# Finer-grained waits on weights and activations, and per-unit release of weight slots, in the row-wise products on the tensor engine

A Trainium2 kernel in raw Bass, reviewed for correctness before it was run.

## The reference

~~~python
import numpy as np
import jax
import jax.numpy as jnp
def _softmax(x, axis=-1):
    return jax.nn.softmax(x, axis=axis)
def _gelu(x):
    return jax.nn.gelu(x, approximate=True)
def _silu(x):
    return jax.nn.silu(x)
def _sigmoid(x):
    return jax.nn.sigmoid(x)
def _layernorm(x, axis=-1, eps=1e-05):
    m = jnp.mean(x, axis=axis, keepdims=True)
    v = jnp.var(x, axis=axis, keepdims=True)
    return (x - m) / jnp.sqrt(v + eps)
def _scatter_add(tgt, idx, src, axis=0):
    return tgt.at[idx].add(src)
def _segment_sum(src, seg, n):
    return jax.ops.segment_sum(src, seg, n)
kernel_name = 'mk_gnn_ffn_d1_gnn_r8_d0979a'
def setup_inputs(seed: int=0):
    np.random.seed(seed)
    _w = jnp.asarray
    def _rec_inputs():
        import jax
        import jax.numpy as jnp
        _gk = jax.random.key(seed)
        x = -8.776e-05 + 1 * jax.random.normal(jax.random.fold_in(_gk, 1), (1250, 512), jnp.float32)
        _s = jax.random.randint(jax.random.fold_in(_gk, 2), (20000,), 0, 1250, jnp.int32)
        _d = jax.random.randint(jax.random.fold_in(_gk, 3), (20000,), 0, 1250, jnp.int32)
        _loop = jnp.arange(1250, dtype=jnp.int32)
        src = jnp.concatenate([_s, _d, _loop])
        dst = jnp.concatenate([_d, _s, _loop])
        _o = jnp.argsort(dst, stable=True)
        src = src[_o]
        dst = dst[_o]
        return (x, src, dst)
    x, src, dst = _rec_inputs()
    def _L0_gnn_setup():
        import jax, jax.numpy as jnp
        import numpy as np
        N_NODES = 1250
        D_IN = 512
        D_HID = 512
        D_OUT = 512
        N_EDGES = 20000
        def sage_conv(x, edge_index, W_l, b_l, W_r):
            src, dst = (edge_index[0], edge_index[1])
            msgs = x[src]
            agg = jax.ops.segment_sum(msgs, dst, num_segments=x.shape[0])
            cnt = jax.ops.segment_sum(jnp.ones((msgs.shape[0],), x.dtype), dst, num_segments=x.shape[0])
            agg = agg / jnp.maximum(cnt, 1.0)[:, None]
            return agg @ W_l.T + b_l + x @ W_r.T
        key = jax.random.key(seed)
        ks = jax.random.split(key, 8)
        s = lambda d: 1.0 / np.sqrt(d)
        x = jax.random.normal(ks[0], (N_NODES, D_IN), dtype=jnp.float32)
        edge_index = jax.random.randint(ks[1], (2, N_EDGES), 0, N_NODES, dtype=jnp.int64)
        W1_l = jax.random.uniform(ks[2], (D_HID, D_IN), jnp.float32, -s(D_IN), s(D_IN))
        b1 = jax.random.uniform(ks[3], (D_HID,), jnp.float32, -s(D_IN), s(D_IN))
        W1_r = jax.random.uniform(ks[4], (D_HID, D_IN), jnp.float32, -s(D_IN), s(D_IN))
        W2_l = jax.random.uniform(ks[5], (D_OUT, D_HID), jnp.float32, -s(D_HID), s(D_HID))
        b2 = jax.random.uniform(ks[6], (D_OUT,), jnp.float32, -s(D_HID), s(D_HID))
        W2_r = jax.random.uniform(ks[7], (D_OUT, D_HID), jnp.float32, -s(D_HID), s(D_HID))
        return {'x': x, 'edge_index': edge_index, 'W1_l': W1_l, 'b1': b1, 'W1_r': W1_r, 'W2_l': W2_l, 'b2': b2, 'W2_r': W2_r}
    _L0_gnn_all = _L0_gnn_setup()
    _L0_gnn_in = {k: v for k, v in _L0_gnn_all.items() if k in ('W1_l', 'b1', 'W1_r', 'W2_l', 'b2', 'W2_r')}
    del _L0_gnn_all
    def _L0_ffn_setup():
        import jax, jax.numpy as jnp
        import numpy as np
        D = 512
        H = 8
        K = 4
        HD = D // H
        def _ln(x, w, b, eps=1e-05):
            m = x.mean(-1, keepdims=True)
            v = ((x - m) ** 2).mean(-1, keepdims=True)
            return (x - m) / jnp.sqrt(v + eps) * w + b
        def _spatial_experts(xn, idx, in_w, in_b, out_w, out_b):
            W = in_w[idx]
            qkv = jnp.einsum('btd,bed->bte', xn, W) + in_b[idx][:, None, :]
            q, k, v = jnp.split(qkv, 3, axis=-1)
            B, T, _ = xn.shape
            q = q.reshape(B, T, H, HD) * HD ** (-0.5)
            k = k.reshape(B, T, H, HD)
            v = v.reshape(B, T, H, HD)
            att = jax.nn.softmax(jnp.einsum('bthd,bshd->bhts', q, k), axis=-1)
            o = jnp.einsum('bhts,bshd->bthd', att, v).reshape(B, T, D)
            return jnp.einsum('btd,bod->bto', o, out_w[idx]) + out_b[idx][:, None, :]
        def _temporal_experts(xt, idx, qw, qb, kw, kb, vw, vb, pw, pb):
            B, T, _ = xt.shape
            q = (jnp.einsum('btd,bod->bto', xt, qw[idx]) + qb[idx][:, None, :]).reshape(B, T, H, HD)
            k = (jnp.einsum('btd,bod->bto', xt, kw[idx]) + kb[idx][:, None, :]).reshape(B, T, H, HD)
            v = (jnp.einsum('btd,bod->bto', xt, vw[idx]) + vb[idx][:, None, :]).reshape(B, T, H, HD)
            logits = jnp.einsum('bthd,bshd->bhts', q, k) * HD ** (-0.5)
            causal = jnp.tril(jnp.ones((T, T), dtype=bool))
            logits = jnp.where(causal, logits, -jnp.inf)
            att = jax.nn.softmax(logits, axis=-1)
            o = jnp.einsum('bhts,bshd->bthd', att, v).reshape(B, T, D)
            o = jnp.einsum('btd,bod->bto', o, pw[idx]) + pb[idx][:, None, :]
            return xt + o
        def _cross_mha(q_in, kv_in, in_w, in_b, out_w, out_b):
            B, T, _ = q_in.shape
            S = kv_in.shape[1]
            Wq, Wk, Wv = (in_w[:D], in_w[D:2 * D], in_w[2 * D:])
            bq, bk, bv = (in_b[:D], in_b[D:2 * D], in_b[2 * D:])
            q = (q_in @ Wq.T + bq).reshape(B, T, H, HD) * HD ** (-0.5)
            k = (kv_in @ Wk.T + bk).reshape(B, S, H, HD)
            v = (kv_in @ Wv.T + bv).reshape(B, S, H, HD)
            att = jax.nn.softmax(jnp.einsum('bthd,bshd->bhts', q, k), axis=-1)
            o = jnp.einsum('bhts,bshd->bthd', att, v).reshape(B, T, D)
            return o @ out_w.T + out_b
        key = jax.random.key(seed)
        ks = iter(jax.random.split(key, 40))
        B, T = (256, 64)
        p = lambda *shape: jax.random.normal(next(ks), shape, dtype=jnp.float32) * 0.02
        inp = {'x': jax.random.normal(next(ks), (B, T, D), dtype=jnp.float32), 'router_w1': p(128, D), 'router_b1': jnp.zeros((128,), jnp.float32), 'router_w2': p(2 * K, 128), 'router_b2': jnp.zeros((2 * K,), jnp.float32), 'norm_s_w': jnp.ones((D,), jnp.float32), 'norm_s_b': jnp.zeros((D,), jnp.float32), 'norm_t_w': jnp.ones((D,), jnp.float32), 'norm_t_b': jnp.zeros((D,), jnp.float32), 'sp_in_w': p(K, 3 * D, D), 'sp_in_b': jnp.zeros((K, 3 * D), jnp.float32), 'sp_out_w': p(K, D, D), 'sp_out_b': jnp.zeros((K, D), jnp.float32), 'tq_w': p(K, D, D), 'tq_b': jnp.zeros((K, D), jnp.float32), 'tk_w': p(K, D, D), 'tk_b': jnp.zeros((K, D), jnp.float32), 'tv_w': p(K, D, D), 'tv_b': jnp.zeros((K, D), jnp.float32), 'tp_w': p(K, D, D), 'tp_b': jnp.zeros((K, D), jnp.float32), 'cross_in_w': p(3 * D, D), 'cross_in_b': jnp.zeros((3 * D,), jnp.float32), 'cross_out_w': p(D, D), 'cross_out_b': jnp.zeros((D,), jnp.float32), 'norm_mlp_w': jnp.ones((D,), jnp.float32), 'norm_mlp_b': jnp.zeros((D,), jnp.float32), 'mlp_w1': p(4 * D, D), 'mlp_b1': jnp.zeros((4 * D,), jnp.float32), 'mlp_w2': p(D, 4 * D), 'mlp_b2': jnp.zeros((D,), jnp.float32)}
        return inp
    _L0_ffn_all = _L0_ffn_setup()
    _L0_ffn_in = {k: v for k, v in _L0_ffn_all.items() if k in ('router_w1', 'router_b1', 'router_w2', 'router_b2', 'norm_s_w', 'norm_s_b', 'norm_t_w', 'norm_t_b', 'sp_in_w', 'sp_in_b', 'sp_out_w', 'sp_out_b', 'tq_w', 'tq_b', 'tk_w', 'tk_b', 'tv_w', 'tv_b', 'tp_w', 'tp_b', 'cross_in_w', 'cross_in_b', 'cross_out_w', 'cross_out_b', 'norm_mlp_w', 'norm_mlp_b', 'mlp_w1', 'mlp_b1', 'mlp_w2', 'mlp_b2')}
    del _L0_ffn_all
    return {'x': x, 'src': src, 'dst': dst, 'L0_gnn_W1_l': _L0_gnn_in['W1_l'], 'L0_gnn_b1': _L0_gnn_in['b1'], 'L0_gnn_W1_r': _L0_gnn_in['W1_r'], 'L0_gnn_W2_l': _L0_gnn_in['W2_l'], 'L0_gnn_b2': _L0_gnn_in['b2'], 'L0_gnn_W2_r': _L0_gnn_in['W2_r'], 'L0_ffn_router_w1': _L0_ffn_in['router_w1'], 'L0_ffn_router_b1': _L0_ffn_in['router_b1'], 'L0_ffn_router_w2': _L0_ffn_in['router_w2'], 'L0_ffn_router_b2': _L0_ffn_in['router_b2'], 'L0_ffn_norm_s_w': _L0_ffn_in['norm_s_w'], 'L0_ffn_norm_s_b': _L0_ffn_in['norm_s_b'], 'L0_ffn_norm_t_w': _L0_ffn_in['norm_t_w'], 'L0_ffn_norm_t_b': _L0_ffn_in['norm_t_b'], 'L0_ffn_sp_in_w': _L0_ffn_in['sp_in_w'], 'L0_ffn_sp_in_b': _L0_ffn_in['sp_in_b'], 'L0_ffn_sp_out_w': _L0_ffn_in['sp_out_w'], 'L0_ffn_sp_out_b': _L0_ffn_in['sp_out_b'], 'L0_ffn_tq_w': _L0_ffn_in['tq_w'], 'L0_ffn_tq_b': _L0_ffn_in['tq_b'], 'L0_ffn_tk_w': _L0_ffn_in['tk_w'], 'L0_ffn_tk_b': _L0_ffn_in['tk_b'], 'L0_ffn_tv_w': _L0_ffn_in['tv_w'], 'L0_ffn_tv_b': _L0_ffn_in['tv_b'], 'L0_ffn_tp_w': _L0_ffn_in['tp_w'], 'L0_ffn_tp_b': _L0_ffn_in['tp_b'], 'L0_ffn_cross_in_w': _L0_ffn_in['cross_in_w'], 'L0_ffn_cross_in_b': _L0_ffn_in['cross_in_b'], 'L0_ffn_cross_out_w': _L0_ffn_in['cross_out_w'], 'L0_ffn_cross_out_b': _L0_ffn_in['cross_out_b'], 'L0_ffn_norm_mlp_w': _L0_ffn_in['norm_mlp_w'], 'L0_ffn_norm_mlp_b': _L0_ffn_in['norm_mlp_b'], 'L0_ffn_mlp_w1': _L0_ffn_in['mlp_w1'], 'L0_ffn_mlp_b1': _L0_ffn_in['mlp_b1'], 'L0_ffn_mlp_w2': _L0_ffn_in['mlp_w2'], 'L0_ffn_mlp_b2': _L0_ffn_in['mlp_b2']}
def reference(x, src, dst, L0_gnn_W1_l, L0_gnn_b1, L0_gnn_W1_r, L0_gnn_W2_l, L0_gnn_b2, L0_gnn_W2_r, L0_ffn_router_w1, L0_ffn_router_b1, L0_ffn_router_w2, L0_ffn_router_b2, L0_ffn_norm_s_w, L0_ffn_norm_s_b, L0_ffn_norm_t_w, L0_ffn_norm_t_b, L0_ffn_sp_in_w, L0_ffn_sp_in_b, L0_ffn_sp_out_w, L0_ffn_sp_out_b, L0_ffn_tq_w, L0_ffn_tq_b, L0_ffn_tk_w, L0_ffn_tk_b, L0_ffn_tv_w, L0_ffn_tv_b, L0_ffn_tp_w, L0_ffn_tp_b, L0_ffn_cross_in_w, L0_ffn_cross_in_b, L0_ffn_cross_out_w, L0_ffn_cross_out_b, L0_ffn_norm_mlp_w, L0_ffn_norm_mlp_b, L0_ffn_mlp_w1, L0_ffn_mlp_b1, L0_ffn_mlp_w2, L0_ffn_mlp_b2):
    import jax
    import jax.numpy as jnp
    def _L0_gnn_ref(x, edge_index, W1_l, b1, W1_r, W2_l, b2, W2_r):
        import jax, jax.numpy as jnp
        import numpy as np
        N_NODES = 1250
        D_IN = 512
        D_HID = 512
        D_OUT = 512
        N_EDGES = 20000
        def sage_conv(x, edge_index, W_l, b_l, W_r):
            src, dst = (edge_index[0], edge_index[1])
            msgs = x[src]
            agg = jax.ops.segment_sum(msgs, dst, num_segments=x.shape[0])
            cnt = jax.ops.segment_sum(jnp.ones((msgs.shape[0],), x.dtype), dst, num_segments=x.shape[0])
            agg = agg / jnp.maximum(cnt, 1.0)[:, None]
            return agg @ W_l.T + b_l + x @ W_r.T
        h = jax.nn.relu(sage_conv(x, edge_index, W1_l, b1, W1_r))
        return sage_conv(h, edge_index, W2_l, b2, W2_r)
    def _L0_ffn_ref(x, router_w1, router_b1, router_w2, router_b2, norm_s_w, norm_s_b, norm_t_w, norm_t_b, sp_in_w, sp_in_b, sp_out_w, sp_out_b, tq_w, tq_b, tk_w, tk_b, tv_w, tv_b, tp_w, tp_b, cross_in_w, cross_in_b, cross_out_w, cross_out_b, norm_mlp_w, norm_mlp_b, mlp_w1, mlp_b1, mlp_w2, mlp_b2):
        import jax, jax.numpy as jnp
        import numpy as np
        D = 512
        H = 8
        K = 4
        HD = D // H
        def _ln(x, w, b, eps=1e-05):
            m = x.mean(-1, keepdims=True)
            v = ((x - m) ** 2).mean(-1, keepdims=True)
            return (x - m) / jnp.sqrt(v + eps) * w + b
        def _spatial_experts(xn, idx, in_w, in_b, out_w, out_b):
            W = in_w[idx]
            qkv = jnp.einsum('btd,bed->bte', xn, W) + in_b[idx][:, None, :]
            q, k, v = jnp.split(qkv, 3, axis=-1)
            B, T, _ = xn.shape
            q = q.reshape(B, T, H, HD) * HD ** (-0.5)
            k = k.reshape(B, T, H, HD)
            v = v.reshape(B, T, H, HD)
            att = jax.nn.softmax(jnp.einsum('bthd,bshd->bhts', q, k), axis=-1)
            o = jnp.einsum('bhts,bshd->bthd', att, v).reshape(B, T, D)
            return jnp.einsum('btd,bod->bto', o, out_w[idx]) + out_b[idx][:, None, :]
        def _temporal_experts(xt, idx, qw, qb, kw, kb, vw, vb, pw, pb):
            B, T, _ = xt.shape
            q = (jnp.einsum('btd,bod->bto', xt, qw[idx]) + qb[idx][:, None, :]).reshape(B, T, H, HD)
            k = (jnp.einsum('btd,bod->bto', xt, kw[idx]) + kb[idx][:, None, :]).reshape(B, T, H, HD)
            v = (jnp.einsum('btd,bod->bto', xt, vw[idx]) + vb[idx][:, None, :]).reshape(B, T, H, HD)
            logits = jnp.einsum('bthd,bshd->bhts', q, k) * HD ** (-0.5)
            causal = jnp.tril(jnp.ones((T, T), dtype=bool))
            logits = jnp.where(causal, logits, -jnp.inf)
            att = jax.nn.softmax(logits, axis=-1)
            o = jnp.einsum('bhts,bshd->bthd', att, v).reshape(B, T, D)
            o = jnp.einsum('btd,bod->bto', o, pw[idx]) + pb[idx][:, None, :]
            return xt + o
        def _cross_mha(q_in, kv_in, in_w, in_b, out_w, out_b):
            B, T, _ = q_in.shape
            S = kv_in.shape[1]
            Wq, Wk, Wv = (in_w[:D], in_w[D:2 * D], in_w[2 * D:])
            bq, bk, bv = (in_b[:D], in_b[D:2 * D], in_b[2 * D:])
            q = (q_in @ Wq.T + bq).reshape(B, T, H, HD) * HD ** (-0.5)
            k = (kv_in @ Wk.T + bk).reshape(B, S, H, HD)
            v = (kv_in @ Wv.T + bv).reshape(B, S, H, HD)
            att = jax.nn.softmax(jnp.einsum('bthd,bshd->bhts', q, k), axis=-1)
            o = jnp.einsum('bhts,bshd->bthd', att, v).reshape(B, T, D)
            return o @ out_w.T + out_b
        pooled = x.mean(axis=1)
        h = jax.nn.gelu(pooled @ router_w1.T + router_b1, approximate=False)
        route = jax.nn.softmax(h @ router_w2.T + router_b2, axis=-1)
        idx_s = jnp.argmax(route[:, :K], axis=-1)
        idx_t = jnp.argmax(route[:, K:], axis=-1)
        xn = _ln(x, norm_s_w, norm_s_b)
        spatial_out = _spatial_experts(xn, idx_s, sp_in_w, sp_in_b, sp_out_w, sp_out_b)
        xt = _ln(x, norm_t_w, norm_t_b)
        temporal_out = _temporal_experts(xt, idx_t, tq_w, tq_b, tk_w, tk_b, tv_w, tv_b, tp_w, tp_b)
        fused = _cross_mha(spatial_out, temporal_out, cross_in_w, cross_in_b, cross_out_w, cross_out_b)
        x = x + fused
        h2 = _ln(x, norm_mlp_w, norm_mlp_b)
        x = x + (jax.nn.gelu(h2 @ mlp_w1.T + mlp_b1, approximate=False) @ mlp_w2.T + mlp_b2)
        return x
    edge_index = jnp.stack([src, dst])
    x = x + _L0_gnn_ref(_layernorm(x, axis=-1), edge_index, L0_gnn_W1_l, L0_gnn_b1, L0_gnn_W1_r, L0_gnn_W2_l, L0_gnn_b2, L0_gnn_W2_r)
    x = x + _L0_ffn_ref(_layernorm(x, axis=-1)[None], L0_ffn_router_w1, L0_ffn_router_b1, L0_ffn_router_w2, L0_ffn_router_b2, L0_ffn_norm_s_w, L0_ffn_norm_s_b, L0_ffn_norm_t_w, L0_ffn_norm_t_b, L0_ffn_sp_in_w, L0_ffn_sp_in_b, L0_ffn_sp_out_w, L0_ffn_sp_out_b, L0_ffn_tq_w, L0_ffn_tq_b, L0_ffn_tk_w, L0_ffn_tk_b, L0_ffn_tv_w, L0_ffn_tv_b, L0_ffn_tp_w, L0_ffn_tp_b, L0_ffn_cross_in_w, L0_ffn_cross_in_b, L0_ffn_cross_out_w, L0_ffn_cross_out_b, L0_ffn_norm_mlp_w, L0_ffn_norm_mlp_b, L0_ffn_mlp_w1, L0_ffn_mlp_b1, L0_ffn_mlp_w2, L0_ffn_mlp_b2)[0]
    return x
_drawn_inputs = setup_inputs
def setup_inputs(seed=0):
    import zlib
    import numpy as np
    out = dict(_drawn_inputs(seed))
    spreads = {'L0_ffn_router_b1': (0.0, 0.1),
     'L0_ffn_router_b2': (0.0, 0.46),
     'L0_ffn_norm_s_w': (1.0, 0.6),
     'L0_ffn_norm_s_b': (0.0, 0.8),
     'L0_ffn_norm_t_w': (1.0, 0.6),
     'L0_ffn_norm_t_b': (0.0, 0.764),
     'L0_ffn_sp_in_b': (0.0, 0.8),
     'L0_ffn_sp_out_b': (0.0, 0.8),
     'L0_ffn_tq_b': (0.0, 0.8),
     'L0_ffn_tk_b': (0.0, 2.0),
     'L0_ffn_tv_b': (0.0, 0.8),
     'L0_ffn_tp_b': (0.0, 0.786),
     'L0_ffn_cross_in_b': (0.0, 0.357),
     'L0_ffn_cross_out_b': (0.0, 0.377),
     'L0_ffn_norm_mlp_w': (1.0, 0.6),
     'L0_ffn_norm_mlp_b': (0.0, 0.658),
     'L0_ffn_mlp_b1': (0.0, 0.295),
     'L0_ffn_mlp_b2': (0.0, 0.371)}
    factors = {'L0_gnn_b1': 4.895,
     'L0_ffn_router_w1': 4.81,
     'L0_ffn_router_w2': 4.81,
     'L0_ffn_sp_in_w': 8.0,
     'L0_ffn_sp_out_w': 8.0,
     'L0_ffn_tq_w': 8.0,
     'L0_ffn_tk_w': 8.0,
     'L0_ffn_tv_w': 8.0,
     'L0_ffn_tp_w': 8.0}
    for name, (base, spread) in spreads.items():
        noise = np.random.default_rng([zlib.crc32(name.encode()), seed]).standard_normal(out[name].shape)
        drawn = base * np.exp(spread * noise) if base else spread * noise
        out[name] = jnp.asarray(drawn.astype(out[name].dtype))
    for name, factor in factors.items():
        out[name] = (out[name] * factor).astype(out[name].dtype)
    return out
~~~

## The kernel before

This version passed the check below.

Parts that the change does not touch are left out, as marked.

~~~python
from collections import namedtuple
from contextlib import ExitStack
import concourse.bass as bass
from concourse import mybir
F32 = mybir.dt.float32
F32R = mybir.dt.float32r
BF16 = mybir.dt.bfloat16
I32 = mybir.dt.int32
ALU = mybir.AluOpType
ACT = mybir.ActivationFunctionType
AX = mybir.AxisListType
ds = bass.ds
T, D, H, HD, NEXP = 1250, 512, 8, 64, 4
P = 125
NT = T // P
KC = D // 128
E = 41250
EC = E // P
EQ, EJ = 110, 3
WD = 25
NW = T // WD
WK = WD * NT
EPS = 1e-5
SCALE = float(HD) ** -0.5
BANK = 512
CHUNKS = [(0, 512), (512, 512), (1024, 226)]
EG = 4
EP = -(-EC // EG) * EG
EA = 2
RING = 2
SEG = 5
HG = NT // 2
NQ = 4
ORDER = ["g1l", "g1r", "g2l", "g2r", "qs", "ks", "vs", "us", "qc", "qt", "kt", "vt", "ut", "kc", "vc", "uc"]
UNIT = {n: 4 * i for i, n in enumerate(ORDER)}
# ... lines 36 to 40 left out
ROWB = dict(g1=0, g2=1, vs=2, vt=2 + NEXP, vc=2 + 2 * NEXP, uc=3 + 2 * NEXP, m2=4 + 2 * NEXP)
# ... lines 42 to 81 left out
def gnn_ffn_program(nc, x, src, dst, weights, qkv_bias, out_bias, row_bias, ln_cols, mlp_b1,
                    router_w1, router_w2, router_b1, router_b2, out):
    with ExitStack() as ctx:
        def sb(name, shape, dt=F32):
            return ctx.enter_context(nc.sbuf_tensor(name, shape, dt))
        def sem(name):
            return ctx.enter_context(nc.semaphore(name))
        F = sb("F", [128, 22620])
        R = sb("R", [128, 22740], F32R)
# ... lines 91 to 93 left out
        TB = sb("TB", [128, 3, 512])
# ... lines 95 to 119 left out
        ps = ctx.enter_context(nc.psum_tensor("ps", [128, 8, BANK], F32))
# ... lines 121 to 124 left out
        def cols(a):
            return a.rearrange("p (k t) -> p k t", k=KC)
        AT = F[:, 0:12500].rearrange("p (h d) -> p h d", h=NT)
        RW = rows(F[:, 12500:17620])
        ZT = cols(F[:, 17620:22620])
# ... lines 130 to 152 left out
        QK = F[:, 0:10000].rearrange("p (j m t) -> p j m t", j=2, m=KC)
        V = rows(F[:, 10000:15120])
        XR = cols(F[:, 10000:15000])
        PB = F[:, 15120:17620].rearrange("p (b t) -> p b t", b=2)
        ACC = rows(F[:, 0:5120])
        XL = rows(F[:, 4880:10000])
        YL = V
# ... lines 160 to 164 left out
        mask = TB[0:P, 0, 256:256 + P]
        X0 = (cols(R[:, 0:5000]), cols(R[:, 5000:10000]))
        X1 = (cols(R[:, 10000:15000]), cols(R[:, 15000:20000]))
        Y = (rows(R[:, 10000:15120]), rows(R[:, 15120:20240]))
        AS = [[R[0:P, 20240 + 1250 * p + 625 * h:20240 + 1250 * p + 625 * h + 625]
               .rearrange("p (c d) -> p c d", c=5) for h in range(2)] for p in range(2)]
        HB = 10080
        QSH = [R[:, HB:HB + 1250], R[:, HB + 1250:HB + 2500]]
        QSL = [R[:, HB + 2500:HB + 3750], R[:, HB + 3750:HB + 5000]]
        KS = [R[:, HB + 5000:HB + 6250], R[:, HB + 6250:HB + 7500]]
        VS = [R[0:P, HB + 7500 + 1280 * b:HB + 8780 + 1280 * b].rearrange("p (c n) -> p c n", c=NT) for b in range(2)]
        KT = R[:, HB + 10060:HB + 10060 + 1250]
        PT = [R[0:P, 5040 * p:5040 * p + 5040]
              .rearrange("p (g c s t) -> p g c s t", g=2, c=NT, s=2) for p in range(2)]
        mm_d = nc.dram_tensor("mm_d", [2, EC], F32, kind="Internal").ap()
        x1_d = nc.dram_tensor("x1_d", [NT, P, D], F32, kind="Internal").ap()
        zt_d = nc.dram_tensor("zt_d", [128, KC, T], F32, kind="Internal").ap()
        xt_d = nc.dram_tensor("xt_d", [128, KC, T], F32, kind="Internal").ap()
        qc_d = nc.dram_tensor("qc_d", [128, KC, T], F32, kind="Internal").ap()
        def groups_of(eng, w):
# ... lines 185 to 188 left out
            return first, end
        const_ok, small_in, w_split, w_used = (sem(n) for n in ("const_ok", "small_in", "w_split", "w_used"))
        w_in = [sem("w_in0"), sem("w_in1")]
        ln_names = "src0 src1 var std nrm tr ev lk"
# ... lines 193 to 195 left out
        sp = {n: Sems(sem, "cut_" + n, names) for n, names in
              dict(x="hi lo", h="hi lo", s="val hi lo", os="hi lo", t="val hi lo st0 st1", ot="hi lo", oc="hi lo",
                   m="hi lo").items()}
        pj = {n: Sems(sem, "prod_" + n, names) for n, names in
              dict(g="ps a v", qk="a", v="ps v", u="a v t", uc="ps v", m1="a v t", m2="ps a v").items()}
        A = Sems(sem, "att", "qin0 qin1 cut scores negmax exp tr hi lo pv diag bc bot post lk")
        KS_, KT_, KC_ = Attn(0, False), Attn(1, True), Attn(2, False)
# ... lines 203 to 214 left out
        def _(eng):
            def load_units(unit, count, dram):
                for j in range(count):
                    if not isinstance(unit, int) or unit + j >= 2:
                        eng.wait_ge(w_split, 2 * (unit + j) - 2)
                    eng.dma_start(w_raw[:, j % 2, :], weights[ds(dram + j, 1), :, :].rearrange("a p c -> p (a c)")
                                  ).then_inc(w_in[j % 2], 16)
# ... lines 222 to 231 left out
            def load_heads(K):
                with eng.Fori(0, H // 2) as hp:
                    for b in range(2):
                        eng.wait_ge(A.scores, K.tile(hp, NT * (b - 1) - 1))
# ... lines 236 to 282 left out
            load_row(3, e_t + ROWB["vt"])
            eng.wait_ge(sp["os"].lo, KC)
            eng.wait_ge(zt_st, 16)
            eng.dma_start(ZT, zt_d).then_inc(zt_in, 16)
# ... lines 287 to 293 left out
            eng.dma_start(bcol[:], qkv_bias[ds(e_t + NEXP, 1), :, :].rearrange("a p c -> p (a c)")
                          ).then_inc(bcol_in[2], 16)
            for k in range(KC):
                eng.wait_ge(sp["t"].val, k + 1)
                eng.dma_start(xt_d[:, k, :], PB[:, k % 2, :]).then_inc((sp["t"].st0, sp["t"].st1)[k % 2], 16)
# ... lines 299 to 313 left out
            load_heads(KC_)
            load_row(5, ROWB["uc"])
            eng.wait_ge(A.cut, 21 * H)
            eng.dma_start(XL[0:P], x1_d.rearrange("i p f -> p i f")).then_inc(ln3.src0, 16)
            load_units(UNIT["uc"], 4, C0 + 12)
            load_row(6, ROWB["m2"])
            with eng.Fori(0, NQ) as q:
                load_units(q * 8 + UNIT["mlp"], 4, q * 4 + M0)
# ... lines 322 to 327 left out
        def _(eng):
# ... lines 329 to 336 left out
            for t, step, count, per_partition in ((iota_b[:, 0:250], 1, 250, 0), (woff, WK, NW, 0), (cid, 1, EP // EG, 0),
                                                  (wcol[:, 0:1], 1, 1, WD), (rt[0:1, 16:20], -1, 4, 0)):
                eng.iota(t, pattern=[[step, count]] + ([[0, EG]] if t is cid else []), base=4 if step < 0 else 0, channel_multiplier=per_partition,
                         allow_small_or_imprecise_dtypes=True).then_inc(const_ok, 1)
            eng.memset(zero_b, 0.0).then_inc(const_ok, 1)
# ... lines 342 to 345 left out
            def cut_unit(u, s):
                if isinstance(u, int):
                    eng.wait_ge(w_in[s % 2], 16 * (u // 2 + 1))
                    if u >= 4:
                        eng.wait_ge(w_used, u - 3)
                else:
                    eng.wait_ge(w_in[s % 2], (u - s % 2) * 8 + 16)
                    eng.sem_inc(held, 1)
                    eng.wait_ge(w_used, u - 3)
                    eng.sem_inc(held, 1)
                hi_part(w_hi[:, s, :], w_raw[:, s % 2, :]).then_inc(w_split, 1)
                eng.wait_ge(w_split, 2 * u + 1)
                eng.tensor_tensor(w_lo[:, s, :], w_raw[:, s % 2, :], w_hi[:, s, :].bitcast(F32), ALU.subtract
                                  ).then_inc(w_split, 1)
            def cut_units(unit, end):
                for u in range(unit, end):
                    cut_unit(u, u % 4)
            def cut_heads(K):
# ... lines 364 to 400 left out
            cut_heads(KT_)
            cut_units(UNIT["ut"], UNIT["uc"])
            cut_heads(KC_)
            cut_units(UNIT["uc"], UNIT["mlp"])
            eng.wait_ge(A.cut, 21 * H)
            eng.wait_ge(row_in, 16 * 6)
# ... lines 407 to 415 left out
            for i in range(NT):
                tk = slice(P * i, P * i + P)
                eng.wait_ge(ln3.ev, i + 3)
                eng.tensor_tensor(X0[0][:, :, tk], ZT[:, :, tk], zero[:, :].unsqueeze(2).to_broadcast([128, KC, P]),
                                  ALU.add).then_inc(sp["m"].hi, 1)
            with eng.Fori(0, 2 * NQ) as q:
                for s in range(4):
                    cut_unit(q * 4 + (UNIT["mlp"] + s), s)
        @block.tensor
        def _(eng):
            def three(to, ah, al, bh, bl, first, last):
                eng.matmul(to, ah, bh, start=first, stop=False)
                eng.matmul(to, al, bh, start=False, stop=False)
                return eng.matmul(to, ah, bl, start=False, stop=last)
            def turn(L, b, i):
                eng.wait_ge(L.nrm, i + 1)
                eng.wait_ge(L.ev, i + 1)
                t = 2 if L is ln2 else b
                for k in range(KC):
                    ins = eng.transpose(ps[:, 6 + b, P * k:P * k + P], TB[0:P, t, 128 * k:128 * k + 128],
                                        ident[0:P, 0:P])
                ins.then_inc(L.tr, 1)
            def product_cols(J, unit, X, free, n0=0, k_ready=None, k0=0, last=None):
                for m in range(4):
                    eng.wait_ge(w_split, 2 * (unit + m) + 2)
                    if not isinstance(n0, int) or n0 + m >= 2:
                        eng.wait_ge(free, n0 + m - 1)
                    if last is not None and m < 2:
                        eng.wait_ge(last[0], last[1] - 1 + m)
                    for c, (lo, n) in enumerate(CHUNKS):
                        for k in range(KC):
                            if m == 0 and c == 0 and k_ready is not None:
                                eng.wait_ge(k_ready, k0 + k + 1)
                            wk = slice(128 * k, 128 * k + 128)
                            ins = three(flat(m % 2)[:, lo:lo + n], w_hi[:, m, wk], w_lo[:, m, wk],
                                        X[0][:, k, lo:lo + n], X[1][:, k, lo:lo + n], k == 0, k == KC - 1)
                    ins.then_inc(w_used, 1)
            def product_tile(J, i, unit, X, free, n0=0):
                if not isinstance(n0, int) or n0 + i >= 2:
                    eng.wait_ge(free, n0 + i - 1)
                tk = slice(P * i, P * i + P)
                for k in range(KC):
                    ins = three(ps[0:P, 6 + i % 2, :], X[0][:, k, tk], X[1][:, k, tk],
                                w_hi[:, k, :], w_lo[:, k, :], k == 0, k == KC - 1)
                ins.then_inc(J.ps, 1)
            def product_rows(J, unit, X, free, n0=0, ready=None):
                eng.wait_ge(w_split, 2 * (unit + 3) + 2)
                if ready is not None:
                    eng.wait_ge(ready, KC)
                for i in range(NT):
                    product_tile(J, i, unit, X, free, n0)
                eng.wait_ge(J.ps, n0 + NT)
                eng.sem_inc(w_used, 4)
            pair = eng.alloc_register("pair")
            def adjacency(first_w2, end_w2):
                with eng.Fori(first_w2, end_w2) as w2:
                    for j in range(2):
                        w = 2 * w2 + j
                        acc = ps[:, j, 0:WK]
                        first, end = groups_of(eng, w)
                        eng.wait_ge(at_free, w + 1)
                        eng.matmul(acc, zero_b[:, 0:128], zero_b[:, 0:WK], start=True, stop=False)
                        with eng.Fori(first, end):
                            now = eng.snap(pair)
                            slot = eng.snap(now & (RING - 1))
                            eng.wait_ge(lo_ready, now + 1)
                            eng.wait_ge(key_ready, now + 1)
                            for g in range(EG):
                                ins = eng.matmul(acc, oh_lo[:, ds(slot, 1), g, :].rearrange("p a c -> p (a c)"),
                                                 oh_key[:, ds(slot, 1), g, :].rearrange("p a c -> p (a c)"),
                                                 start=False, stop=False)
                            ins.then_inc(oh_used, 1)
                            eng.reg_add(pair, pair, 1)
                        eng.matmul(acc, zero_b[:, 0:128], zero_b[:, 0:WK], start=False, stop=True).then_inc(at_ready, 1)
            def aggregate(layer, nlo):
                L, A = (ln1, ln2)[layer], ag[layer]
                def sums(i, b):
                    eng.wait_ge(A.dv, i + 1)
                    to, cnt = ps[0:P, b, :], ps[0:P, 2 + b, 0:2]
                    def chunk_hi(h, c):
                        k = 5 * h + c
                        eng.matmul(to, AS[0][h][:, c, :], Y[0][0:P, k, :], start=(k == 0), stop=False)
                        ins = eng.matmul(to, AS[0][h][:, c, :], Y[1][0:P, k, :], start=False, stop=(k == NT - 1))
                        if layer == 0:
                            ins = eng.matmul(cnt, AS[0][h][:, c, :], ones_r[0:P, :], start=(k == 0), stop=(k == NT - 1))
                        return ins
                    for h in range(2):
                        eng.wait_ge(A.hi, 2 * i + h + 1)
                        chunk_hi(h, 0)
# ... lines 505 to 552 left out
            def values(K, hp, g, half):
# ... lines 554 to 560 left out
                for c in range(n // 2 * half, n if half else n // 2):
                    s = 1 if c >= K.blocks[2 * g] else 0
                    for p in range(2):
                        rhs = PT[p][:, g % 2, c, s:2, :].rearrange("p s t -> p (s t)")
                        ins = eng.matmul(ps[:, 6, 126 * s:252], VS[b][:, c, :], rhs, start=(c == 0 and p == 0),
                                         stop=(c == n - 1 and p == 1))
                if half == 0:
                    return
                ins.then_inc(A.pv, 1)
                eng.wait_ge(A.diag, K.group(hp, g))
                for s in range(2):
                    ins = eng.matmul(ps[0:HD, 7, P * s:P * s + P], ones[0:P, :], diag[0:P, s, :], start=True, stop=True)
                ins.then_inc(A.bc, 1)
            def attend(K):
                scores(K, 0, 0)
                def body(hp, first=False, last=False):
                    for n in range(2 * NT):
                        if not (last and n == 2 * NT - 1):
                            scores(K, hp, n + 1)
                        turn_probs(K, hp, n)
                        if n >= 2 or not first:
                            values(K, hp, n // 2 - 1, n % 2)
                    if last:
                        for half in range(2):
                            values(K, hp, 2 * HG - 1, half)
                body(0, first=True)
                with eng.Fori(1, H // 2 - 1) as hp:
                    body(hp)
                body(H // 2 - 1, last=True)
            eng.wait_ge(const_ok, 6)
            eng.wait_ge(e.mm, 1)
            for bank, t in ((4, l_f), (5, k_f)):
                for j in range(EJ):
                    ins = eng.transpose(ps[0:P, bank, EQ * j:EQ * j + EQ], t[:, P * j:P * j + P], ident[0:EQ, 0:EQ])
            ins.then_inc(e.tr, 1)
            with eng.Fori(0, NT // 2) as i2:
                for b in range(2):
                    turn(ln0, b, 2 * i2 + b)
            eng.wait_ge(const_ok, 14)
            eng.wait_ge(e.win, 32)
            eng.reg_mov(pair, 0)
            for seg in range(SEG):
                adjacency(NW // 2 // SEG * seg, NW // 2 // SEG * (seg + 1))
                if seg == 0:
                    eng.wait_ge(w_split, 2 * (UNIT["g1l"] + 3) + 2)
                    eng.wait_ge(sp["x"].lo, KC)
                for i in range(NT // SEG * seg, NT // SEG * (seg + 1)):
                    product_tile(pj["g"], i, UNIT["g1l"], X0, pj["g"].v)
            eng.wait_ge(pj["g"].ps, NT)
            eng.sem_inc(w_used, 4)
            product_rows(pj["g"], UNIT["g1r"], X0, pj["g"].v, n0=NT)
            eng.wait_ge(e.many, 1)
            nlo = eng.value_load(many[0:1, 0:1], min_val=0, max_val=1)
            aggregate(0, nlo)
            product_rows(pj["g"], UNIT["g2l"], X0, pj["g"].v, n0=2 * NT, ready=sp["h"].lo)
            product_rows(pj["g"], UNIT["g2r"], X0, pj["g"].v, n0=3 * NT)
            eng.wait_ge(e.ev, 2)
            eng.matmul(ps[0:1, 4, :], ident[0:1, 1:2], brow[0:1, :], start=True, stop=False)
            aggregate(1, nlo)
            eng.matmul(ps[0:1, 4, :], ident[0:1, 1:2], brow[0:1, :], start=False, stop=True).then_inc(r.tr, 1)
            eng.wait_ge(r.row, 1)
            for k in range(KC):
                ins = eng.matmul(ps[:, 5, k:k + 1], prow[:, 128 * k:128 * k + 128], ones[0:1, 0:1], start=True, stop=True)
            ins.then_inc(r.tr, 1)
            eng.wait_ge(r.in_, 32)
            eng.wait_ge(r.col, 1)
            for k in range(KC):
                ins = eng.matmul(ps[:, 5, 8:9], w1r[:, 128 * k:128 * k + 128], rt[:, 1 + k:2 + k],
                                 start=(k == 0), stop=(k == KC - 1))
            ins.then_inc(r.h, 1)
            eng.wait_ge(r.he, 1)
            eng.matmul(ps[0:1, 5, 16:24], rt[:, 5:6], w2r, start=True, stop=True).then_inc(r.l, 1)
            product_cols(pj["qk"], UNIT["qs"], X0, pj["qk"].a, n0=0, k_ready=sp["s"].lo)
            product_cols(pj["qk"], UNIT["ks"], X0, pj["qk"].a, n0=4)
            product_rows(pj["v"], UNIT["vs"], X0, pj["v"].v, n0=0 * NT)
            attend(KS_)
            product_cols(pj["u"], UNIT["us"], X1, pj["u"].v, k_ready=sp["os"].lo)
            product_cols(pj["qk"], UNIT["qc"], X0, pj["qk"].a, n0=8, k_ready=pj["u"].t,
                         last=(pj["u"].v, 4))
            product_cols(pj["qk"], UNIT["qt"], X0, pj["qk"].a, n0=12, k_ready=sp["t"].lo)
            product_cols(pj["qk"], UNIT["kt"], X0, pj["qk"].a, n0=16)
            product_rows(pj["v"], UNIT["vt"], X0, pj["v"].v, n0=1 * NT)
            attend(KT_)
            product_cols(pj["u"], UNIT["ut"], X1, pj["u"].v, n0=4, k_ready=sp["ot"].lo)
            product_cols(pj["qk"], UNIT["kc"], X0, pj["qk"].a, n0=20, k_ready=pj["u"].t, k0=4,
                         last=(pj["u"].v, 8))
            product_rows(pj["v"], UNIT["vc"], X0, pj["v"].v, n0=2 * NT)
            attend(KC_)
            eng.wait_ge(w_split, 2 * (UNIT["uc"] + 3) + 2)
            eng.wait_ge(sp["oc"].lo, KC)
            for i in range(NT + 2):
                if i < NT:
                    product_tile(pj["uc"], i, UNIT["uc"], X1, pj["uc"].v)
                if i >= 2:
                    j = i - 2
                    eng.wait_ge(ln3.nrm, j + 1)
                    eng.wait_ge(ln3.ev, j + 1)
                    for k in range(KC):
                        ins = eng.transpose(ps[:, 4 + j % 2, P * k:P * k + P], TB[0:P, j % 2, 128 * k:128 * k + 128],
                                            ident[0:P, 0:P])
                    ins.then_inc(ln3.tr, 1)
            eng.wait_ge(pj["uc"].ps, NT)
            eng.sem_inc(w_used, 4)
            def mlp(q):
                u = 8 * q + UNIT["mlp"]
                if isinstance(q, int):
                    eng.wait_ge(sp["m"].lo, NT)
                product_cols(pj["m1"], u, X0, pj["m1"].a, n0=4 * q)
                eng.wait_ge(w_split, 2 * (u + 7) + 2)
                eng.wait_ge(pj["m1"].t, 4 * q + 4)
                for i in range(NT):
                    product_tile(pj["m2"], i, u, X1, pj["m2"].v, n0=NT * q)
                eng.wait_ge(pj["m2"].ps, NT * q + NT)
                eng.sem_inc(w_used, 4)
            mlp(0)
            with eng.Fori(1, NQ) as q:
                mlp(q)
        @block.scalar
        def _(eng):
            eng.wait_ge(const_ok, 5)
            def prime(sem_, n):
                eng.sem_inc(sem_, n)
            def deviation(L, b, n):
                eng.wait_ge(L.var, n + 1)
                eng.activation(sd[0:P, b, 0:1], mv[0:P, b, 1:2], ACT.Sqrt, bias=eps_t[0:P, :]).then_inc(L.std, 1)
            def cols_out(L, b, i, func=ACT.Copy):
                eng.wait_ge(L.tr, i + 3)
                eng.activation(ZT[:, :, ds(i * P, P)],
                               ps[:, 6 + b, 0:KC * P].rearrange("p (k t) -> p k t", k=KC), func).then_inc(L.ev, 1)
            def cut_hi(S, get, X, affine):
                for k in range(KC):
                    if affine:
                        eng.wait_ge(S.val, k + 1)
                    eng.activation(X[0][:, k, :], get(k), ACT.Copy).then_inc(S.hi, 1)
            def bias_cols(J, unit, dst_, bias, scale, n0=0):
                for m in range(4):
                    eng.wait_ge(w_used, unit + m + 1)
                    eng.activation(dst_[:, m, :], flat(m % 2)[:, 0:T], ACT.Identity, bias=bias[:, m:m + 1],
                                   scale=scale).then_inc(J.a, 1)
            def attend(K):
                eng.sem_inc(A.exp, K.total_parts)
                eng.sem_inc(A.hi, K.total)
                eng.sem_inc(A.bot, 2 * HG)
                def exponentials(hp, n, between=None):
                    eng.wait_ge(A.negmax, K.tile(hp, n))
                    eng.wait_ge(A.tr, K.bank(hp, n - 2, K.banks[(n - 2) % (2 * NT)] - 1))
                    w = K.cols[n % (2 * NT)]
                    for p, (lo, hi) in enumerate(((0, min(w, BANK)), (BANK, w))[:K.parts[n % (2 * NT)]]):
                        eng.activation(PB[0:P, n % 2, lo:hi], flat(n % 2)[0:P, lo:hi], ACT.Exp,
                                       bias=ngm[0:P, n % 2:n % 2 + 1], accum_out=rs[0:P, p, n % 4:n % 4 + 1]
                                       ).then_inc(A.exp, 1)
                        if p == 0 and between is not None:
                            bottom(hp, between)
                def probs_hi(hp, n):
# ... lines 715 to 726 left out
                def body(hp, first=False, last=False):
                    for n in range(2 * NT):
                        probs_hi(hp, n)
                        g = n // 2 - 1 if n % 2 == 1 and (n >= 3 or not first) else None
                        if not (last and n == 2 * NT - 1):
                            exponentials(hp, n + 1, g)
                        elif g is not None:
                            bottom(hp, g)
                    if last:
# ... lines 736 to 750 left out
            eng.wait_ge(ln0.ev, NT + 2)
            cut_hi(sp["x"], lambda k: ZT[:, k, :], X0, False)
            def rows_hi(J, n0, first_i=0, end_i=NT):
                for i in range(first_i, end_i):
                    eng.wait_ge(J.ps, n0 + i + 1)
                    eng.activation(Y[0][0:P, i, :], ps[0:P, 6 + i % 2, :], ACT.Copy).then_inc(J.a, 1)
            def aggregate(layer):
                A, L = ag[layer], (ln1, ln2)[layer]
# ... lines 759 to 803 left out
            one_hots(0)
            for seg in range(SEG):
                w0, pairs = NW // SEG * seg, NW // SEG // 2 - (seg == SEG - 1)
                with eng.Fori(0, pairs) as w2:
                    for j in range(2):
                        one_hots(2 * w2 + (w0 + j + 1))
                        window_out(2 * w2 + (w0 + j), j)
                if seg == SEG - 1:
                    one_hots(NW - 1)
                    window_out(NW - 2, 0)
                    window_out(NW - 1, 1)
                rows_hi(pj["g"], 0, NT // SEG * seg, NT // SEG * (seg + 1))
            aggregate(0)
            eng.wait_ge(ln1.ev, NT + 2)
            cut_hi(sp["h"], lambda k: ZT[:, k, :], X0, False)
            rows_hi(pj["g"], 2 * NT)
            aggregate(1)
# ... lines 821 to 827 left out
            eng.activation(rt[:, 5:6], ps[:, 5, 8:9], ACT.Gelu, bias=rt[:, 0:1]).then_inc(r.he, 1)
            cut_hi(sp["s"], lambda k: PB[:, k % 2, :], X0, True)
            eng.wait_ge(biasq, 1)
            bias_cols(pj["qk"], UNIT["qs"], QK[:, 0], bcol_q, SCALE)
            bias_cols(pj["qk"], UNIT["ks"], QK[:, 1], bcol[:, 4:8], 1.0)
            attend(KS_)
            def cut_out(S, K):
                eng.wait_ge(A.post, K.group(H // 2 - 1, 2 * HG - 1))
                cut_hi(S, lambda k: ZT[:, k, :], X1, False)
            def out_hi(J, n0):
                for m in range(4):
                    eng.wait_ge(J.v, n0 + m + 1)
                    eng.activation(X0[0][:, m, :], PB[:, m % 2, :], ACT.Copy).then_inc(J.a, 1)
            cut_out(sp["os"], KS_)
            out_hi(pj["u"], 0)
            eng.wait_ge(biasq, 2)
            bias_cols(pj["qk"], UNIT["qc"], QK[:, 0], bcol_q, SCALE)
            cut_hi(sp["t"], lambda k: PB[:, k % 2, :], X0, True)
            eng.wait_ge(biasq, 3)
            eng.wait_ge(qc_st, 16 * 4)
# ... lines 848 to 854 left out
            attend(KC_)
            cut_out(sp["oc"], KC_)
            for i in range(NT + 2):
                if i < NT:
# ... lines 859 to 861 left out
                if i >= 2:
                    j = i - 2
                    eng.wait_ge(ln3.tr, j + 3)
                    for k in range(KC):
                        ins = eng.activation(ZT[:, k, P * j:P * j + P], ps[:, 4 + j % 2, P * k:P * k + P],
                                             ACT.Identity, bias=lncol[:, 5, k:k + 1], scale=lncol[:, 4, k:k + 1])
                    ins.then_inc(ln3.ev, 1)
            def mlp(q):
                for m in range(4):
                    eng.wait_ge(w_used, 8 * q + (UNIT["mlp"] + m + 1))
                    if not isinstance(q, int) or 4 * q + m >= 2:
                        eng.wait_ge(pj["m1"].t, 4 * q + m - 1)
                    b1 = b1col[:, m:m + 1] if isinstance(q, int) else b1col[:, ds(4 * q + m, 1)]
                    eng.activation(PB[:, m % 2, :], flat(m % 2)[:, 0:T], ACT.Gelu, bias=b1).then_inc(pj["m1"].a, 1)
            mlp(0)
            with eng.Fori(1, NQ) as q:
                mlp(q)
        @block.vector
        def _(eng):
# ... lines 881 to 889 left out
            eng.wait_ge(e.lk, 2)
            link(eng.tensor_scalar(h_f, s_f, float(P), None, ALU.is_ge))
            for j in range(2, NT):
                link(eng.scalar_tensor_tensor(out=h_f, in0=s_f, scalar=float(P * j), in1=h_f, op0=ALU.is_ge, op1=ALU.add))
# ... lines 894 to 915 left out
            eng.wait_ge(e.mmi, 16)
            link(eng.tensor_scalar(wcol[:, 1:2], wcol[:, 0:1], float(WD - 1), None, ALU.add))
            link(eng.tensor_scalar(msk, dbc[:, EC:2 * EC], wcol[:, 0:1], None, ALU.is_ge))
            link(eng.scalar_tensor_tensor(out=msk, in0=dbc[:, 0:EC], scalar=wcol[:, 1:2], in1=msk,
                                          op0=ALU.is_le, op1=ALU.mult))
# ... lines 921 to 923 left out
            link(eng.tensor_reduce(out=wcol[:, 4:5], in_=dbc[:, 0:EC], op=ALU.min, axis=AX.X))
            link(eng.tensor_scalar(wcol[:, 3:4], wcol[:, 2:3], 1.0, None, ALU.max))
            link(eng.tensor_scalar(wcol[:, 5:6], wcol[:, 3:4], -1.0, None, ALU.add))
            link(eng.tensor_scalar(wcol[:, 1:2], wcol[:, 4:5], 1000.0, wcol[:, 5:6], ALU.add, ALU.min))
            eng.tensor_tensor(wcol[:, 6:7], wcol[:, 3:4], wcol[:, 1:2], ALU.subtract).then_inc(e.w, 1)
            eng.scalar_tensor_tensor(out=wcol[:, 7:8].bitcast(I32), in0=wcol[:, 1:2], scalar=128.0, in1=wcol[:, 3:4],
                                     op0=ALU.mult, op1=ALU.add).then_inc(e.w, 1)
            def cut_lo(S, get, X):
                for k in range(KC):
                    eng.wait_ge(S.hi, k + 1)
                    eng.tensor_tensor(X[1][:, k, :], get(k), X[0][:, k, :].bitcast(F32), ALU.subtract).then_inc(S.lo, 1)
            def cut_affine(S, w, b, X, stored=False):
                for k in range(KC):
                    if k >= 2 and stored:
                        eng.wait_ge((S.st0, S.st1)[k % 2], 16)
                    if k >= 2:
# ... lines 940 to 942 left out
                    if k:
                        lo_affine(S, X, k - 1)
                lo_affine(S, X, KC - 1)
            def lo_affine(S, X, k):
                eng.wait_ge(S.hi, k + 1)
                eng.tensor_tensor(X[1][:, k, :], PB[:, k % 2, :], X[0][:, k, :].bitcast(F32), ALU.subtract
                                  ).then_inc(S.lo, 1)
            eng.wait_ge(ln0.ev, NT + 2)
            cut_lo(sp["x"], lambda k: ZT[:, k, :], X0)
            eng.wait_ge(e.win, 32)
            eng.wait_ge(e.ev, 2)
# ... lines 954 to 965 left out
            def aggregate(layer, nlo):
                A, L = ag[layer], (ln1, ln2)[layer]
# ... lines 968 to 973 left out
                def finish(i, b):
# ... lines 975 to 978 left out
                    if layer == 0:
                        c(eng.tensor_scalar(cntm[0:P, b:b + 1], ps[0:P, 2 + b, 0:1], 1.0, None, ALU.max))
                        c(eng.reciprocal(rc, cntm[0:P, b:b + 1]))
                        eng.wait_ge(L.tr, i + 1)
# ... lines 983 to 993 left out
                    c(eng.reciprocal(sd[0:P, b, 1:2], sd[0:P, b, 0:1]))
                    m1 = mr1[0:P, ds(i, 1), :].rearrange("p a c -> p (a c)")
                    eng.tensor_copy(m1[:, 0:1], mv[0:P, b, 0:1]).then_inc(L.lk, 1)
                    eng.tensor_copy(m1[:, 1:2], sd[0:P, b, 1:2]).then_inc(L.lk, 1)
                    eng.tensor_scalar(TB[0:P, b, :], rw, mv[0:P, b, 0:1], sd[0:P, b, 1:2],
                                      ALU.subtract, ALU.mult).then_inc(ysum, 1)
# ... lines 1000 to 1016 left out
            link(eng.tensor_reduce(out=wide[:, NW:NW + 1], in_=wide[:, 0:NW], op=ALU.max, axis=AX.X))
            eng.tensor_scalar(many[:, :], wide[:, NW:NW + 1], float(4096 // (P * EG)), None, ALU.is_gt
                              ).then_inc(e.many, 1)
            eng.wait_ge(e.many, 1)
            nlo = eng.value_load(many[0:1, 0:1], min_val=0, max_val=1)
            pair = eng.alloc_register("pair")
            eng.reg_mov(pair, 0)
            for seg in range(SEG):
                with eng.Fori(NW // SEG * seg, NW // SEG * (seg + 1)) as w:
                    first, end = groups_of(eng, w)
# ... lines 1027 to 1062 left out
            def scaled_bias(n, came):
                eng.wait_ge(came, 16)
                eng.tensor_scalar(bcol_q[:], bcol[:, 0:4], SCALE, None, ALU.mult).then_inc(biasq, 1)
            def attend(K):
                eng.sem_inc(A.negmax, 2 * NT)
# ... lines 1068 to 1075 left out
                def greatest(c, n):
                    eng.wait_ge(A.scores, K.tile(c.hp, n))
# ... lines 1078 to 1130 left out
            def clear_pads():
                for p in range(2):
                    for s in range(2):
                        ins = eng.memset(PT[p][:, :, :, s, P:P + 1].rearrange("p g c t -> p g (c t)").bitcast(F32), 0.0)
                        ins.then_inc(pad_ok, 1)
            def out_val(J, unit, n0, residual=False):
                for m in range(4):
                    eng.wait_ge(w_used, unit + m + 1)
                    if residual:
                        ins = eng.scalar_tensor_tensor(out=PB[:, m % 2, :], in0=flat(m % 2)[:, 0:T],
# ... lines 1141 to 1173 left out
            J = pj["uc"]
# ... lines 1175 to 1203 left out
            for i in range(NT):
                eng.tensor_tensor(ACC[0:P, i, :], ACC[0:P, i, :], brow[0:P, :], ALU.add).then_inc(pj["m2"].a, 1)
            eng.wait_ge(pj["m2"].a, NT)
            def mlp(q):
                J1, J2 = pj["m1"], pj["m2"]
                for m in range(4):
                    eng.wait_ge(J1.a, 4 * q + m + 1)
                    if m == 0 and not isinstance(q, int):
                        eng.wait_ge(J2.ps, NT * q)
                    eng.tensor_scalar(X1[0][:, m, :], PB[:, m % 2, :], 1.0, None, ALU.mult).then_inc(J1.v, 1)
                    eng.wait_ge(J1.v, 4 * q + m + 1)
                    eng.tensor_tensor(X1[1][:, m, :], PB[:, m % 2, :], X1[0][:, m, :].bitcast(F32), ALU.subtract
# ... lines 1216 to 1226 left out
            for m in range(4):
                eng.wait_ge(J1.a, 4 * q + m + 1)
                eng.tensor_scalar(X1[0][:, m, :], PB[:, m % 2, :], 1.0, None, ALU.mult).then_inc(J1.v, 1)
                eng.wait_ge(J1.v, 4 * q + m + 1)
                eng.tensor_tensor(X1[1][:, m, :], PB[:, m % 2, :], X1[0][:, m, :].bitcast(F32), ALU.subtract
# ... lines 1232 to 1238 left out
def kernel(**inputs):
# ... lines 1240 to 1283 left out
    for name, v in data.items():
        v = np.ascontiguousarray(v)
        arrays[f"in_{name}"] = v
        args.append(nc.dram_tensor(f"in_{name}", v.shape, mybir.dt.from_np(v.dtype), kind="ExternalInput").ap())
    out = nc.dram_tensor("out_x", (NT, P, D), F32, kind="ExternalOutput").ap()
# ... lines 1289 to 1292 left out
~~~

## The change

The row-wise products used to hold back their first matmul until all four weight units and all four activation slices were ready, and gave back the four weight slots together at the end. Now the first tile waits for each contraction slice just before using it. The last tile releases each weight slot right after its final matmul, so GpSimd can start cutting the next weights sooner. The waits and releases move into `product_tile`, so the graph, attention and MLP products all share them.

~~~diff
--- before.py
+++ after.py
@@ -449,24 +449,28 @@
                             wk = slice(128 * k, 128 * k + 128)
                             ins = three(flat(m % 2)[:, lo:lo + n], w_hi[:, m, wk], w_lo[:, m, wk],
                                         X[0][:, k, lo:lo + n], X[1][:, k, lo:lo + n], k == 0, k == KC - 1)
                     ins.then_inc(w_used, 1)
-            def product_tile(J, i, unit, X, free, n0=0):
+            def product_tile(J, i, unit, X, free, n0=0, ready=None, k0=0):
                 if not isinstance(n0, int) or n0 + i >= 2:
                     eng.wait_ge(free, n0 + i - 1)
                 tk = slice(P * i, P * i + P)
                 for k in range(KC):
+                    if i == 0:
+                        eng.wait_ge(w_split, 2 * (unit + k) + 2)
+                        if ready is not None:
+                            eng.wait_ge(ready, k0 + k + 1)
                     ins = three(ps[0:P, 6 + i % 2, :], X[0][:, k, tk], X[1][:, k, tk],
                                 w_hi[:, k, :], w_lo[:, k, :], k == 0, k == KC - 1)
+                    if i == NT - 1 and k < KC - 1:
+                        ins.then_inc(w_used, 1)
                 ins.then_inc(J.ps, 1)
+                if i == NT - 1:
+                    eng.wait_ge(J.ps, n0 + NT)
+                    eng.sem_inc(w_used, 1)
             def product_rows(J, unit, X, free, n0=0, ready=None):
-                eng.wait_ge(w_split, 2 * (unit + 3) + 2)
-                if ready is not None:
-                    eng.wait_ge(ready, KC)
                 for i in range(NT):
-                    product_tile(J, i, unit, X, free, n0)
-                eng.wait_ge(J.ps, n0 + NT)
-                eng.sem_inc(w_used, 4)
+                    product_tile(J, i, unit, X, free, n0, ready)
             pair = eng.alloc_register("pair")
             def adjacency(first_w2, end_w2):
                 with eng.Fori(first_w2, end_w2) as w2:
                     for j in range(2):
@@ -600,15 +604,10 @@
             eng.wait_ge(e.win, 32)
             eng.reg_mov(pair, 0)
             for seg in range(SEG):
                 adjacency(NW // 2 // SEG * seg, NW // 2 // SEG * (seg + 1))
-                if seg == 0:
-                    eng.wait_ge(w_split, 2 * (UNIT["g1l"] + 3) + 2)
-                    eng.wait_ge(sp["x"].lo, KC)
                 for i in range(NT // SEG * seg, NT // SEG * (seg + 1)):
-                    product_tile(pj["g"], i, UNIT["g1l"], X0, pj["g"].v)
-            eng.wait_ge(pj["g"].ps, NT)
-            eng.sem_inc(w_used, 4)
+                    product_tile(pj["g"], i, UNIT["g1l"], X0, pj["g"].v, ready=sp["x"].lo)
             product_rows(pj["g"], UNIT["g1r"], X0, pj["g"].v, n0=NT)
             eng.wait_ge(e.many, 1)
             nlo = eng.value_load(many[0:1, 0:1], min_val=0, max_val=1)
             aggregate(0, nlo)
@@ -645,34 +644,26 @@
             product_cols(pj["qk"], UNIT["kc"], X0, pj["qk"].a, n0=20, k_ready=pj["u"].t, k0=4,
                          last=(pj["u"].v, 8))
             product_rows(pj["v"], UNIT["vc"], X0, pj["v"].v, n0=2 * NT)
             attend(KC_)
-            eng.wait_ge(w_split, 2 * (UNIT["uc"] + 3) + 2)
-            eng.wait_ge(sp["oc"].lo, KC)
             for i in range(NT + 2):
                 if i < NT:
-                    product_tile(pj["uc"], i, UNIT["uc"], X1, pj["uc"].v)
+                    product_tile(pj["uc"], i, UNIT["uc"], X1, pj["uc"].v, ready=sp["oc"].lo)
                 if i >= 2:
                     j = i - 2
                     eng.wait_ge(ln3.nrm, j + 1)
                     eng.wait_ge(ln3.ev, j + 1)
                     for k in range(KC):
                         ins = eng.transpose(ps[:, 4 + j % 2, P * k:P * k + P], TB[0:P, j % 2, 128 * k:128 * k + 128],
                                             ident[0:P, 0:P])
                     ins.then_inc(ln3.tr, 1)
-            eng.wait_ge(pj["uc"].ps, NT)
-            eng.sem_inc(w_used, 4)
             def mlp(q):
                 u = 8 * q + UNIT["mlp"]
                 if isinstance(q, int):
                     eng.wait_ge(sp["m"].lo, NT)
                 product_cols(pj["m1"], u, X0, pj["m1"].a, n0=4 * q)
-                eng.wait_ge(w_split, 2 * (u + 7) + 2)
-                eng.wait_ge(pj["m1"].t, 4 * q + 4)
                 for i in range(NT):
-                    product_tile(pj["m2"], i, u, X1, pj["m2"].v, n0=NT * q)
-                eng.wait_ge(pj["m2"].ps, NT * q + NT)
-                eng.sem_inc(w_used, 4)
+                    product_tile(pj["m2"], i, u + 4, X1, pj["m2"].v, n0=NT * q, ready=pj["m1"].t, k0=4 * q)
             mlp(0)
             with eng.Fori(1, NQ) as q:
                 mlp(q)
         @block.scalar
~~~

## The check

The check is the build for the chip, then a run in the instruction-level simulator with its race detector on. The run must end, and the outputs must be finite and agree with the reference within bounds. The ways it can end:

A. it passes
B. a data race: two accesses to the same memory (SBUF, PSUM or DRAM) that nothing orders, a PSUM bank conflict among them
C. a semaphore race: a wait that different increments can meet, or an increment or clear that is not ordered with a wait and can change what the wait sees
D. deadlock or hang: instructions wait on each other for ever, whether the build finds the cycle, the simulator stops, or the run times out
E. NaN or inf turns up in an output or on the way
F. wrong values: finite, but they differ from the reference by more than the check allows
G. a read of memory that was never written or still holds another tile's data, or an access out of bounds
H. the build refuses the kernel: no space, an operand or instruction that the hardware rules do not allow, or a check of the builder such as low-precision accumulation
I. the chip stops the program with an error

## The review, before the run

**Weight slots, `w_used`.** GpSimd overwrites `w_hi[:, s, :]` and `w_lo[:, s, :]` for unit u after `w_used >= u - 3`.
- In tile 9, slices k = 0, 1, 2 each carry `ins.then_inc(w_used, 1)`. `ins` is the third matmul of `three`, the one reading `w_lo`.
- Tiles 0 to 8 come earlier in the PE queue, and matmuls complete in program order (the Trainium skill, "TensorE: Matmul & The Clock Gate").
- So `w_used = unit + k + 1` really frees slot k for unit `unit + k + 4`.
- The k = 3 matmul carries `J.ps`. `eng.wait_ge(J.ps, n0 + NT)` then precedes `sem_inc(w_used, 1)`, so the sequencer increment cannot overtake the matmul increments.
- The total per product is 3 + 1 = 4, as before. Later thresholds such as `unit + m + 1` and `8 * q + UNIT["mlp"] + m + 1` keep their meaning.

**Weight readiness.** Tile 0 waits for `2 * (unit + k) + 2`, the value after both cuts of that unit.
- For m2 the argument becomes `u + 4`. At k = 3 this gives 2(u+7)+2, the old bound.
- At q = 0 the waits are 138, 140, 142 and 144, matching units 68 to 71.
- Tiles 1 to 9 inherit these waits from PE order.

**Activation readiness.** `cut_lo` raises `lo` once per k, in order, after waiting for `hi`. So `lo >= k + 1` covers both `X[0][:, k]` and `X[1][:, k]` for x and h.
- The `oc` call is not shown. The old wait to KC and the per-k use of `sp["os"].lo` suggest the same helper.
- For m2, `pj["m1"].t >= 4q + k + 1` follows the vector engine's writes of both halves of slice k.
- Vector rewrites X1 only after `J2.ps >= NT * q`, unchanged.

**PSUM bank 6 written earlier.** This is the main new exposure, since tile 0 can start after one slice instead of four.
- g1l: `sp["x"].lo >= 1` already follows `ln0.ev >= NT + 2`, so the transposes are out of banks 6 and 7.
- g2l: `sp["h"].lo >= 1` follows `ln1.ev >= NT + 2`.
- uc: `oc` starts after the last `A.post`, so attention has finished with banks 6 and 7.
- m2, q = 0: `sp["m"].lo >= NT` implies the uc tiles were consumed.
- m2, q > 0: `free >= 10q - 1` covers the last user of bank 6.
- The GELU may still be reading `flat(1)` while m2 tile 0 starts. `flat` is not shown, but attention runs `values` in banks 6 and 7 beside scores in `flat`, so `flat` must lie in banks 0 to 5.
- vs, vt and vc have no `ready`. Their X0 slices and banks were already covered by preceding column products.

**Accumulation.** Pausing tile 0 between slices is harmless. No other matmul enters bank 6 in between, and start and stop flags are unchanged.

**Deadlock.** PE emits no signal inside tile 0 before its last matmul, so moving its waits there cannot close a cycle. Release in tile 9 is only earlier. The `J.ps` wait is on PE's own earlier matmul, also inside the uc loop before the last transposes.

**Lost transitive ordering.** This deserves the least trust. After `load_units`, the sync queue has seen unit+1 cut, which formerly implied the whole previous row product was done and now implies only two released slots.
- Most of the visible later DMAs have their own waits (`A.cut`, `sp["os"].lo`, `zt_st` among them), or write only `w_raw` under `w_split`.
- At the end of a cut group GpSimd still needs a multiple of four, as before.
- Some early sync code is hidden, so a little risk remains.

**Build.** Each matmul carries one increment. Symbolic waits have forms already used in `product_cols` and the old MLP code, and at most three precede one matmul, as before.

**Numerics.** The same products are summed in the same order.

Chances: A 89%, B 4%, C 3%, D 1%, E 0.5%, F 1%, G 0.5%, H 0.5%, I 0.5%.

Forecast: A

## The result

The version passed the check.

## Which parts matter

Each of these was run through the same check:

- the change without its part at lines 458 to 468 (from `ins = three(ps[0:P, 6 + i % 2, :], X[0][:, k, tk], X[1][:, k, tk],`) of the kernel before: failed with a data race ("RaceCondition: Single-core race (core 0) / READ(w_hi) without proper synchronization with prior op WRITE(w_hi) which is Pool instruction #20, but this READ is only synchronized with Pool instructions through #19. / Prior Instruction I-874 :  PL TensorTensor wait:S[w_in0]>=16 out=[dt.float32r@w_hi_set:[[2048, 128], [1, 512]]] in=[dt.float32@w_raw_set:[[1024, 128], [1, 512]], dt.float32@zero_set:[[1, 128], [0, 512]]] op=AluOpType.add  update:S[w_split]++1")
- the change without its part at lines 604 to 610 (from `if seg == 0:`) of the kernel before: failed with a data race ("RaceCondition: Single-core race (core 0) / WRITE(w_hi) without proper synchronization with prior op READ(w_hi) which is PE instruction #808, but this WRITE is only synchronized with PE instructions through #794. / Prior Instruction I-2808 :  PE Matmult out=[dt.float32@ps_set+3584:[[4096, 125], [1, 512]]] in=[dt.float32r@w_hi_set:[[2048, 128], [1, 512]], dt.float32r@R_set+5125:[[22740, 128], [1, 125]]] start_tensor_calc=False stop_tensor_calc=False tile_size=(128, 128) tile_position=(0, 0) ")

## Why

**Where readiness is now checked.** The before code waited in the callers: `eng.wait_ge(w_split, 2 * (unit + 3) + 2)` in `product_rows`, and copies of it in the g1l, uc and MLP code. The change deletes those and puts `eng.wait_ge(w_split, 2 * (unit + k) + 2)` into tile 0, ahead of slice k. Each unit raises `w_split` by two, one for the high cut and one for the low cut, so this value means that slot k holds both halves of unit `unit + k`. Tiles 1 to 9 follow in PE order.

The first run with a part left out decides this. Without lines 458 to 468, `product_tile` accepts `ready` but does nothing with it and releases no slot, while the g1l code has already lost its own waits. The tool reports `READ(w_hi)` against a Pool write with `wait:S[w_in0]>=16`. In `cut_unit` that threshold on `w_in[0]` is unit 0, the first g1l unit. So for g1l the new waits in tile 0 are what orders the read after the cut.

**Where slots are given back.** Tile 9 attaches `ins.then_inc(w_used, 1)` to the last matmul of slices 0, 1 and 2. That matmul is the last reader of slot k, and `cut_unit` refills the slot for unit `unit + k + 4` after `eng.wait_ge(w_used, u - 3)`, which is `unit + k + 1`. The fourth release comes after `eng.wait_ge(J.ps, n0 + NT)`. The total stays four per product, as before.

The second run decides the count. With lines 604 to 610 kept as they were, g1l adds its old `eng.sem_inc(w_used, 4)` to the new four, so `w_used` reaches 8 before g1r (units 4 to 7) starts. Unit 8 needs only 5 to overwrite slot 0. The reported read has `ps_set+3584`, which is bank 7 (7 × 512), and `R_set+5125`, which is `X0[1]` at 5000 plus 125: tile 1, slice 0, the second matmul of `three`. If only matmuls are numbered, tile 0 takes 12 and this one is the fourteenth, and 794 + 14 = 808. That fits g1r with PE ordered only up to the end of g1l. The assignment to g1r is inferred.

**Activation slices.** `cut_lo` raises `S.lo` once per k, after waiting for `S.hi`, so `eng.wait_ge(ready, k0 + k + 1)` covers both halves of slice k. For m2, `k0=4 * q` gives 4q + 1 to 4q + 4, and the last equals the old bound. A missing `k0` would leave later quarters with waits already met (not run).

**The m2 unit.** The call passes `u + 4`, so the waits end at 2(u + 7) + 2, the old bound. Passing `u` would wait on values that `product_cols` had already met, leaving the m2 cuts unordered with the reads (not run).

**PSUM and progress.** `eng.wait_ge(free, n0 + i - 1)` is unchanged. A pause between slices puts no other PE write into the bank being accumulated. PE signals nothing inside tile 0 before its last matmul, so the later placed waits hold back no increment that was sent earlier before.

**Not settled.** The uc and MLP edits were not left out, and the `product_rows` edit was left out together with the one in `product_tile`. Part of the vector and sync code is left out above, so the mapping of `pj["m1"].t` and `sp["oc"].lo` to slices, and the loss of implied ordering on the sync queue, rest on the pass rather than on lines. No timing is shown, so the gain in speed is not shown either.

## On a chip

No run on a chip is shown. The per-slot release rests on matmuls completing in program order and on increments attached to the matmul firing at completion, as the Trainium skill states in "PSUM — Partial Sum Buffer", and `product_tile` guards its one bare `sem_inc` with `eng.wait_ge(J.ps, n0 + NT)`. Whether the overlap saves time on the chip is open.

## The review in hindsight

The forecast was right. Two steps decided it. The first was the count "The total per product is 3 + 1 = 4, as before", together with the release threshold `unit + k + 1`. The second was that the tile 0 waits end at the old bounds, as with 138 to 144 for m2 at q = 0.

The two runs with a part left out fall on those two points: without the new waits the g1l read of `w_hi` races with its cut, and with a doubled release the refill races with a later read.

The place it called least trusted, ordering once implied on the sync queue, did not fail. The review said openly that hidden lines kept it from closing that, and the pass closes it only for this program. It looked at the callers mainly for bounds. It could have said that the callers had to be edited together with the helper, since a caller left as it was would release twice; that is a gap in emphasis rather than an error.

## What to carry to other kernels

When waits and releases move from callers into a helper, check every caller for both faults: a wait removed with nothing replacing it, and an old release left beside the new one. Both run variants above show such a mismatch as a data race on the weight buffer. Recount the releases per product against the refill threshold, because a surplus can show up in the next user of the slot. Attach each early release to the last matmul that reads the slot, and put a bare semaphore increment behind a wait on that matmul's completion.
